# A change to a kernel

A Trainium2 kernel in raw Bass. Each change is traced through the code before it is run; then its result is given, and at the end why.

## The inputs

From the reference program:

~~~python
kernel_name = 'mk_seq_postln_d1_jaxref_r8_65ff3b'
~~~

The reference program's inputs, by name, type and shape:

~~~text
L0_attn_hidden_states: float32 [2, 1024, 128]
L0_attn_Wq: float32 [128, 128]
L0_attn_bq: float32 [128]
L0_attn_Wk: float32 [128, 128]
L0_attn_bk: float32 [128]
L0_attn_Wv: float32 [128, 128]
L0_attn_bv: float32 [128]
L0_ffn_ln1_g: float32 [128]
L0_ffn_ln1_b: float32 [128]
L0_ffn_ln2_g: float32 [128]
L0_ffn_ln2_b: float32 [128]
L0_ffn_wq: float32 [128, 128]
L0_ffn_bq: float32 [128]
L0_ffn_wk: float32 [128, 128]
L0_ffn_bk: float32 [128]
L0_ffn_wv: float32 [128, 128]
L0_ffn_bv: float32 [128]
L0_ffn_wo: float32 [128, 128]
L0_ffn_bo: float32 [128]
L0_ffn_gate_w: float32 [128, 8]
L0_ffn_gate_b: float32 [8]
L0_ffn_w1: float32 [8, 128, 512]
L0_ffn_b1: float32 [8, 512]
L0_ffn_w2: float32 [8, 512, 128]
L0_ffn_b2: float32 [8, 128]
~~~

## The kernel

This version passes the check below. Parts that the changes do not touch are left out, as marked.

~~~python
from contextlib import ExitStack
import numpy as np
import concourse.bass as bass
from concourse import mybir
ALU = mybir.AluOpType
ACT = mybir.ActivationFunctionType
AX_X = mybir.AxisListType.X
F32 = mybir.dt.float32
I32 = mybir.dt.int32
BF16 = mybir.dt.bfloat16
P = 128
B, SEQ, HS = 2, 1024, 128
H, D = 16, 8
BLK = 64
TT = SEQ // P
G = B * TT
E, F = 8, 512
FC = F // P
PAIRS = H // 2
UNITS = B * PAIRS
# ... lines 21 to 27 left out
SCALE = float(np.float32(1.0 / np.sqrt(D)))
EPS = 1e-5
ROOT_STEPS = 3
NQ = 4
ROWS6 = 6 * D
ROWS9 = ROWS6 + 3
# ... lines 34 to 40 stand in the diff
    return BLK * {0: 0, SEQ // BLK - 1: 1, 1: SEQ // BLK - 1}.get(i, i)
def heads_of(u):
    p, odd = divmod(u % PAIRS, 2)
    return 4 * p + odd, 4 * p + 2 + odd
class Layer:
# ... lines 46 to 56 stand in the diff
    L.kinds = ["full"]
# ... lines 58 to 75 stand in the diff
    def single_v(h, e, j, col):
        o = j // 2 * P
        return [(h, j % 2, e, (col, BLK), "upp", block_col(2 * j - 1) // P, o),
                (h, j % 2, e, (col, BLK), "low", block_col(2 * j + 2) // P, o + BLK)]
    t1, t6 = block_col(2) // P, block_col(13) // P
    first = [dict(n=512, mms=[(ALL, i * P, (t * P, P), (0, 1, 0, P)) for i, t in enumerate(range(4 * s, 4 * s + 4))])
             for s in range(2)]
    odd = dict(n=512, mms=[(ALL, 0, (0, P), (P, 4, 2 * P, P))])
    even = dict(n=512, mms=[(ALL, 0, (0, P), (2 * P, 3, 2 * P, P)),
# ... lines 85 to 87 left out
                            (UPP, 448, (block_col(1), BLK), (t7 + BLK, 1, 0, BLK))])
    own = dict(n=512, mms=[(ALL, (j - 1) * P, (j * P, P), (j * P, 1, 0, P)) for j in range(1, 5)])
    rest = dict(n=512, mms=[(ALL, (j - 5) * P, (j * P, P), (j * P, 1, 0, P)) for j in (5, 6)] +
# ... lines 91 to 96 stand in the diff
        dict(last=1, mms=both(lambda h: [(h, 0, 0, (0, P), "full", 0, 0), (h, 1, 1, (0, 512), "full", 0, 0)] +
                              [(h, 0, 0, (t * P, P), "full", t, 0) for t in range(1, 4)])),
        dict(last=3, mms=both(lambda h: [(h, 0, 2, (0, P), "full", 4, 0), (h, 1, 3, (384, BLK), "low", TT - 1, 384),
# ... lines 100 to 103 left out
        dict(last=4, mms=both(lambda h: [(h, j % 2, 4, ((j - 1) * P, P), "full", j, j // 2 * P) for j in range(1, 5)])),
        dict(last=5, mms=both(lambda h: [(h, j % 2, 5, ((j - 5) * P, P), "full", j, j // 2 * P) for j in (5, 6)] +
                              [x for a, b_ in ((1, 2), (3, 4))
                               for pair in zip(single_v(h, 5, a, 2 * P + (a - 1) * BLK),
                                               single_v(h, 5, b_, 2 * P + (b_ - 1) * BLK)) for x in pair])),
        dict(last=6, mms=both(lambda h: [x for pair in zip(single_v(h, 6, 5, 0), single_v(h, 6, 6, BLK)) for x in pair]))]
    L.kinds = ["full", "low", "upp"]
    return L
def mark_ends(L):
    flat = [(g, i, m[:2]) for g, gr in enumerate(L.av_groups) for i, m in enumerate(gr["mms"])]
    first, final = {}, {}
    for g, i, key in flat:
        first.setdefault(key, (g, i))
        final[key] = (g, i)
    for g, gr in enumerate(L.av_groups):
        gr["mms"] = [m + (first[m[:2]] == (g, i), final[m[:2]] == (g, i)) for i, m in enumerate(gr["mms"])]
    return L
QKV_STEPS = [("XT", 0, 0), ("XT", 1, 2)] + \
# ... lines 122 to 128 left out
NORM_STEPS = [("RES", 0, 0)] + [("SUM", (0, i), 4 + i) for i in range(TT // 2)] + [("ROOT", 0, 8)] + \
    [("SCALE", (0, i), 13 + i) for i in range(TT // 2)] + [("SUM", (1, i), 17 + i) for i in range(TT // 2)] + \
    [("ROOT", 1, 21)] + [("SCALE", (1, i), 26 + i) for i in range(TT // 2)] + [("AFFINE", 0, 29), ("AFFINE", 1, 32)]
POST_STEPS = [("CT", 0, 0), ("CT", 1, 2), ("WO", 0, 4), ("WO", 1, 6)] + \
# ... lines 133 to 202 stand in the diff
        def pb(name, shape, dt=F32):
            return ctx.enter_context(nc.psum_tensor(name, shape, dt))
        def sem(name):
            return ctx.enter_context(nc.semaphore(name))
        X = sb("X", [P, G, HS])
        X1 = sb("X1", [P, G, HS])
        CTX = sb("CTX", [P, TT, B, H * D])
        XT = sb("XT", [P, G * P])
        HN2 = sb("HN2", [P, G, ROW])
        VST = sb("VST", [P, TT, B, H * D])
        QS = sb("QS", [P, B, NSLOT, 2, SEQ], BF16)
        QKT = sb("QKT", [P, NQ, 2, SEQ], BF16)
        TQ = [sb(f"TQ{i}", [P, 512]) for i in range(4)]
        WRAW = sb("WRAW", [P, 3, HS])
        WQKV = sb("WQKV", [P, 3 * HS])
        WF = sb("WF", [P, 3 * HS])
        BQK = sb("BQK", [P, 2, 2])
        BV = sb("BV", [P, 2, HS])
        WO = sb("WO", [P, HS])
# ... lines 222 to 224 left out
        B1R = sb("B1R", [E * FC, P])
        IDF = sb("IDF", [P, P])
# ... lines 227 to 233 stand in the diff
        OS = sb("OS", [P, 512])
        RS = sb("RS", [P, 32])
# ... lines 236 to 263 left out
        XSB = QKT[:].rearrange("p i w t -> p (i w t)").bitcast(F32)[:, 0:SLOTS * ROW].rearrange("p (s n) -> p s n", n=ROW)
# ... lines 265 to 267 left out
        HT = [work[:, o + i * F:o + (i + 1) * F] for i in range(ROUND)]
# ... lines 269 to 271 left out
        WC = [free[:, (E + i) * WEXP:(E + i + 1) * WEXP] for i in range(2)] + \
# ... lines 273 to 275 left out
        ID1 = [sb(f"ID1{i}", [P, 1], mybir.dt.uint32) for i in range(ROUND)]
        MOE = CTX[:].rearrange("p t b c -> p (t b) c")
# ... lines 278 to 299 stand in the diff
        s_res = sem("s_res"); s_newton = sem("s_newton"); s_aff = sem("s_aff")
        s_woe = sem("s_woe"); s_oh = sem("s_oh"); s_xt = sem("s_xt"); s_xte = sem("s_xte")
        s_count = sem("s_count"); s_pos = sem("s_pos"); s_zero = sem("s_zero"); s_zeroed = sem("s_zeroed")
        s_tri = sem("s_tri"); s_jc = sem("s_jc"); s_we = sem("s_we"); s_scat = sem("s_scat")
        s_xs = [sem(f"s_xs{i}") for i in range(SLOTS // 8)]
        s_wc = sem("s_wc"); s_h = sem("s_h"); s_hte = sem("s_hte"); s_ids = sem("s_ids")
        s_y = sem("s_y"); s_ye = sem("s_ye"); s_id = sem("s_id")
        s_back = [sem(f"s_back{i}") for i in range(ROUND)]; s_moe = [sem(f"s_moe{b}") for b in range(B)]
        s_fin = sem("s_fin"); s_fin1 = sem("s_fin1")
# ... lines 309 to 329 stand in the diff
            w, half = k
            return 2 * half + (1 - w)
        def part(b, w, slot, half):
            return QS[:, b, slot, w, half * 512:(half + 1) * 512]
# ... lines 334 to 336 left out
        def root_steps(eng, ops, s, count, v, y, t):
            for i in range(ROOT_STEPS):
                for j, ins in enumerate((lambda: ops.tensor_tensor(t, y, y, ALU.mult),
# ... lines 340 to 342 left out
                    ins().then_inc(s, 1)
                    eng.wait_ge(s, count + 4 * i + j + 1)
        block = ctx.enter_context(nc.Block())
        @block.sync
        def _(sp):
# ... lines 348 to 366 left out
            sp.dma_start(GB[:], gate_b.partition_broadcast(P)).then_inc(s_small, 16)
            for i, v in enumerate((ln1_g, ln1_b, ln2_g, ln2_b, fbo)):
                sp.dma_start(ROWS[:, i, :], v.partition_broadcast(P)).then_inc(s_small, 16)
            sp.dma_start(B1R[:], b1.rearrange("e (c f) -> (e c) f", f=P)).then_inc(s_small, 16)
            sp.wait_ge(s_zero, 1)
# ... lines 372 to 374 left out
            def do(kind, li, u, k):
                v = UNITS * li + u
                if kind == "LOAD":
                    b = u // PAIRS
                    if u % PAIRS == 0:
                        if (li, b) == (0, 0):
                            sp.wait_ge(s_first, 4 * 3)
                        else:
                            sp.wait_ge(s_split4, 6 * 4 * (2 * li + b))
# ... lines 384 to 390 stand in the diff
                                     ).then_inc(s_load[v % NQ], 16)
                if kind == "MT":
                    wait_out(sp, (kind, li, u, k))
                    for h in range(2):
                        row = 64 * h + ROWS6
                        sp.dma_start(QKT[row:row + 3, v % NQ, 0, :].rearrange("s (t q) -> s t q", t=TT),
                                     MT[v % 2][h * 3 * TT:(h + 1) * 3 * TT, :]).then_inc(s_mrow[v % 2], 16)
            for act_ in ACTS:
                do(*act_)
            for i in range(NQ):
                sp.wait_ge(s_load[i], 32 * (2 * UNITS // NQ))
            sp.dma_start(WA[:, :, 0:F], w1.rearrange("e h f -> h e f")).then_inc(s_we, 16)
# ... lines 403 to 405 left out
            sp.dma_start(WA[:, :, B2_AT:B1_AT], b2.rearrange("e n -> (e n)").partition_broadcast(P)
                         .rearrange("p (e n) -> p e n", n=HS)).then_inc(s_we, 16)
# ... lines 408 to 429 left out
        def _(pool):
# ... lines 431 to 459 left out
            def do(kind, li, u, k):
                v = UNITS * li + u
                if kind == "PJQ" and (li, u) == (0, 0):
                    w, half = k
# ... lines 464 to 467 left out
                if kind in ("P0", "P1", "P2", "P3", "P4"):
                    w, half = k
                    i = piece(li, u, k)
                    c = 6 * (4 * (2 * li + u - 1) + i)
                    hi, mid, lo = (Q_HI, Q_MID, Q_LO) if w == 0 else (K_HI, K_MID, K_LO)
# ... lines 473 to 513 left out
                if kind == "V":
                    L, b = LAYERS[li], u // PAIRS
                    if u % PAIRS == 0:
                        wait_out(pool, ("PJV", li, b, 1))
                    wait(pool, s_av, before(NAV, v - 1))
                    h0 = heads_of(u)[0]
                    src = VST[:, :, b, :].rearrange("p t (r d) -> p t r d", d=D)[:, :, h0:h0 + 3:2, :]
                    for i, kd in enumerate(L.kinds):
# ... lines 522 to 536 stand in the diff
                    pool.wait_ge(s_split, c + 2)
                    nc.gpsimd.tensor_copy(m[:, :, 1, :], r).then_inc(s_split, 1)
                    pool.wait_ge(s_split, c + 3)
                    nc.gpsimd.tensor_tensor(m[:, :, 2, :], r, m[:, :, 1, :], ALU.subtract).then_inc(s_split, 1)
# ... lines 541 to 563 left out
                    pool.indirect_dma_start(out=YS, out_offset=bass.IndirectOffsetOnAxis(ap=ID1[i][:], axis=0),
                                            in_=YT[i], in_offset=None).then_inc(s_back[i], 16)
# ... lines 566 to 573 stand in the diff
            scaled = [False]
            def do(kind, li, u, k):
                v = UNITS * li + u
                if kind == "EXP" and not scaled[0]:
                    act.wait_ge(s_small, 16 * 12)
                    nc.scalar.mul(WF[:, 0:HS], WF[:, 0:HS], SCALE).then_inc(s_wready, 1)
# ... lines 580 to 622 stand in the diff
            with act.Fori(0, SLOTS // ROUND) as r:
                for i in range(ROUND):
# ... lines 625 to 628 left out
                    nc.scalar.copy(WC[i].unsqueeze(1), WA[:, bass.ds(e, 1), :]).then_inc(s_wc, 1)
# ... lines 630 to 635 left out
        def _(dve):
            chain = [0]
            def link(ins):
                chain[0] += 1
                ins.then_inc(s_dve, 1)
                dve.wait_ge(s_dve, chain[0])
            def step(ins):
                chain[0] += 1
                ins.then_inc(s_dve, 1)
# ... lines 645 to 651 left out
            def do(kind, li, u, k):
                v = UNITS * li + u
                if kind == "PJQ" and (li, u) == (0, 0):
                    w, half = k
# ... lines 656 to 663 stand in the diff
                    nc.vector.tensor_tensor(part(u, w, lo[0], half), TQ[i][:], part(u, w, mid[0], half),
                                            ALU.subtract).then_inc(s_first, 1)
                    nc.vector.tensor_copy(part(u, w, mid[1], half), part(u, w, mid[0], half)).then_inc(s_first, 1)
                if kind == "PJV":
                    if li == 1:
# ... lines 669 to 676 stand in the diff
                    if li == 1 and k[0] == 0:
                        dve.wait_ge(s_res, u + 1)
# ... lines 679 to 681 left out
                    wait(dve, s_norm, TT * n if k[0] == 0 else TT * n - TT + 2 * k[1] + 2)
                    tiles = (2 * k[1], 2 * k[1] + 1)
# ... lines 684 to 706 left out
                if kind == "AFFINE" and (li, u) == (2, 1):
                    dve.wait_ge(s_norm, TT * (4 + u) + 4 * k + 4)
                    xb = HN2[:, TT + 4 * k:TT + 4 * k + 4, 0:HS]
                    link(nc.vector.tensor_tensor(xb, xb, ROWS[:, 2:3, :].broadcast_to([P, 4, HS]), ALU.mult))
# ... lines 711 to 752 stand in the diff
                                            cells[:, :, 0:D].rearrange("p (t r) d -> p t r d", r=4),
                                            RS[:].rearrange("p (t r) -> p t r", r=4).unsqueeze(3).broadcast_to([P, TT, 4, D]),
                                            ALU.mult).then_inc(s_dread, 1)
            for act_ in ACTS:
                do(*act_)
            wait_out(dve, ("GATE", 2, 1, 0))
# ... lines 759 to 830 left out
            for b in range(B):
                g0, g1 = b * TT, (b + 1) * TT
# ... lines 833 to 845 left out
                nc.vector.tensor_scalar(NMR[:, g0:g1], NMR[:, g0:g1], -1.0, None, ALU.mult).then_inc(s_stat, 1)
# ... lines 847 to 850 left out
        @block.tensor
        def _(pe):
# ... lines 853 to 865 stand in the diff
                if n == 1:
                    return line[:, c0:c0 + width]
                cells = line.rearrange("r (c q) -> r c q", q=width)
                i, by = c0 // width, apart // width
                return cells[:, i:i + by * (n - 1) + 1:by, :]
            def spread(ps, of):
                return ps if of[1] == 1 else ps.rearrange("p (c q) -> p c q", c=of[1])
            def do(kind, li, u, k):
                v = UNITS * li + u
                if kind == "XT":
                    if li == 0:
                        pe.wait_ge(s_x[u], 16 * 5)
                    else:
                        pe.wait_ge(s_src, 2 * u + k + 1)
# ... lines 880 to 886 stand in the diff
                    if (li, u) == (1, 0):
                        pe.wait_ge(s_wready, 3)
                        pe.wait_ge(s_small, 16 * 12)
# ... lines 890 to 957 stand in the diff
                    if k == 0:
# ... lines 959 to 965 stand in the diff
                                        PR[:, (before(NX, v) + e) % RING, h, c0:c0 + cn],
                                        start=first and v % 2 == 0, stop=final and v % 2 == 1,
                                        skip_group_check=True, tile_position=(0, r))
                    ins.then_inc(s_av, 1)
                if kind == "MT":
# ... lines 971 to 987 stand in the diff
            pe.wait_ge(s_tri, 3)
            oh = OH[:].rearrange("p g e -> p (g e)")
            pe.matmul(PO[:, 0:G * E], TRI[:], oh, start=True, stop=True).then_inc(s_count, 1)
            pe.matmul(RB[0][:, 0:G * E], ONES[:], oh, start=True, stop=True).then_inc(s_count, 1)
            pe.matmul(RB[0][:, 2 * P:2 * P + 1], TRI[:], ONES[:, 0:1], start=True, stop=True).then_inc(s_count, 1)
            for q in range(SLOTS // 4):
                pe.wait_ge(s_xs[q // 2], 16)
                wait(pe, s_xte, q - 1)
                for t in range(4):
                    ins = pe.transpose(XB[q % 2][:, t * P:(t + 1) * P], XSB[:, 4 * q + t, 0:HS], IDF[:])
                ins.then_inc(s_xt, 1)
# ... lines 999 to 1002 left out
            with pe.Fori(0, SLOTS // ROUND) as r:
                for step_, i in MOE_ORDER:
                    n = r * ROUND + i
                    if step_ == "w1":
                        pe.wait_ge(s_wc, n + 1)
                        pe.wait_ge(s_hte, (n + 1) * FC)
                        for f in range(FC):
                            ins = pe.matmul(TB[i][:, f * P:(f + 1) * P], WC[i][:, f * P:(f + 1) * P],
                                            XST[:, bass.ds(n * P, P)], start=True, stop=True)
                        ins.then_inc(s_h, 1)
                    else:
                        pe.wait_ge(s_hte, (n + ROUND + 1) * FC)
                        pe.wait_ge(s_ye, n + 1)
                        for f in range(FC):
                            ins = pe.matmul(YB[i], HT[i][:, f * P:(f + 1) * P],
# ... lines 1018 to 1024 left out
def kernel(**inputs):
# ... lines 1026 to 1031 left out
    for name in _NAMES:
        a = _np.ascontiguousarray(inputs[name])
        arrays[f"in_{name}_dram"] = a
        args.append(nc.dram_tensor(f"in_{name}_dram", a.shape, _mybir.dt.from_np(a.dtype), kind="ExternalInput").ap())
    args.append(nc.dram_tensor("out_0_dram", (B, SEQ, HS), F32, kind="ExternalOutput").ap())
# ... lines 1037 to 1039 left out
~~~

## The check

Each version is built for the chip and then run in the instruction-level simulator with its race detector on. The run must end, and the outputs must be finite and agree with the reference within bounds. A version can fail by a data race, a semaphore race, a deadlock, NaN or inf, wrong values, a read of memory that it has not written, or a refusal by the build. The simulator fills memory that was never written with NaN and refuses most reads of bytes that still belong to an earlier tile. The race detector takes semaphore waits and drains, with what follows from them, as order. Queue order serves between TensorE's matmuls and transposes, except in the row-tile case below; on another engine it does not order a compute instruction's write after an earlier compute instruction's read, whatever the distance. It also counts as data races, when nothing orders them, two engines on one PSUM bank and 32-partition quadrant, reads included; two matmuls from different row tiles of one tiling mode into one bank and quadrant; and two Pool instructions in which different Q7 cores both read or both write the same 16 partitions, the cores being counted from each operand's start partition. A wait on an engine's compute instruction covers its earlier compute instructions. Most reads of SBUF or PSUM bytes last written under another tensor's name are refused, padding included.

## Change 1, to the kernel above

~~~diff
--- before.py
+++ after.py
@@ -34,7 +34,7 @@
 NSLOT = 6
 Q_HI, Q_MID, Q_LO = (0, 1, 2), (3, 4), (5,)
 K_HI, K_MID, K_LO = (0, 3, 5), (1, 4), (2,)
-NR = 3
+NR, NE = 2, 3
 RING = 8
 ALL, LOW, UPP = (0, P), (0, BLK), (BLK, P)
 def block_col(i):
@@ -46,11 +46,11 @@
     pass
 def full_layer():
     L = Layer()
-    L.max_steps = [dict(n=512, col=(k, t), mms=[(ALL, 0, (t * P, P), (k * 512, 1, 0, 512))])
-                   for t in range(TT) for k in range(2)]
-    L.halves = TT
+    L.max_acts = [dict(tiles=(t,), n=1024, mms=[(ALL, k * 512, (t * P, P), (k * 512, 1, 0, 512)) for k in range(2)])
+                  for t in range(TT)]
     L.exp_steps = [dict(n=512, mms=[(ALL, 0, (kt * P, P), (a * P, 4, 2 * P, P))])
                    for kt in range(TT) for a in range(2)]
+    L.exp_acts = [(2 * kt, 2 * kt + 1) for kt in range(TT)]
     L.av_groups = [dict(last=2 * kt + 1,
                         mms=[(h, a, 2 * kt + a, (0, 512), "full", kt, 0) for a in range(2) for h in range(2)])
                    for kt in range(TT)]
@@ -58,18 +58,17 @@
     return L
 def block_layer():
     L = Layer()
-    L.max_steps = [dict(n=512, col=(k, 0), mms=[(ALL, 0, (0, P), (k * 512, 1, 0, 512))]) for k in range(2)]
-    for j in range(1, TT - 1):
-        L.max_steps.append(dict(n=320, col=(0, j), mms=[
-            (ALL, 0, (j * P, P), (0, 2, j * P, P)),
-            (LOW, 2 * P, (j * P, BLK), (block_col(2 * j - 1), 1, 0, BLK)),
-            (UPP, 2 * P, (j * P + BLK, BLK), (block_col(2 * j + 2), 1, 0, BLK))]))
     t7 = (TT - 1) * P
-    L.max_steps.append(dict(n=256, col=(0, TT - 1), mms=[
+    L.max_acts = [dict(tiles=(0,), n=1024, mms=[(ALL, k * 512, (0, P), (k * 512, 1, 0, 512)) for k in range(2)])]
+    for j in range(1, TT - 1, 2):
+        L.max_acts.append(dict(tiles=(j, j + 1), n=320, mms=[m for i in (0, 1) for m in [
+            (ALL, 512 * i, ((j + i) * P, P), (0, 2, (j + i) * P, P)),
+            (LOW, 512 * i + 2 * P, ((j + i) * P, BLK), (block_col(2 * (j + i) - 1), 1, 0, BLK)),
+            (UPP, 512 * i + 2 * P, ((j + i) * P + BLK, BLK), (block_col(2 * (j + i) + 2), 1, 0, BLK))]]))
+    L.max_acts.append(dict(tiles=(TT - 1,), n=256, mms=[
         (ALL, 0, (t7, P), (0, 1, 0, P)),
         (LOW, P, (t7, BLK), (block_col(13), 1, 0, P)),
         (UPP, P, (t7 + BLK, BLK), (block_col(2), 2, block_col(1) - block_col(2), BLK))]))
-    L.halves = 1
     def single(j, col):
         return [(LOW, col, (block_col(2 * j + 2), BLK), (j * P + BLK, 1, 0, BLK)),
                 (UPP, col, (block_col(2 * j - 1), BLK), (j * P, 1, 0, BLK))]
@@ -91,6 +90,7 @@
                 [m for j in range(1, 5) for m in single(j, 2 * P + (j - 1) * BLK)])
     ends = dict(n=P, mms=[m for j in (5, 6) for m in single(j, (j - 5) * BLK)])
     L.exp_steps = [first[0], odd, first[1], even, own, rest, ends]
+    L.exp_acts = [(0, 1), (2, 3), (4, 5), (6,)]
     def both(f):
         return [x for pair in zip(f(0), f(1)) for x in pair]
     L.av_groups = [
@@ -133,70 +133,75 @@
     [("SUM", (0, i), 8 + i) for i in range(TT // 2)] + [("ROOT", 0, 12)] + \
     [("SCALE", (0, i), 17 + i) for i in range(TT // 2)] + [("AFFINE", 0, 20), ("AFFINE", 1, 23), ("NT", 0, 26),
                                                            ("NT", 1, 28), ("GATE", 0, 31)]
-MAX_LEN = (9.0, 20.5)
+UNIT_LEN = (9.0, 19.2)
 LEAD = 7.0
 START = 17.0
 def between(steps, li, b, t0, pace=1.0):
     return [(t0 + pace * t, 9, kind, li, b, k) for kind, k, t in steps]
 def plan(layers):
-    max_at, exp_at = [], []
+    beats, max_at = [], []
     t = START
     for v in range(2 * UNITS):
+        n = 2 * len(layers[v // UNITS].max_acts)
         max_at.append(t)
-        t += MAX_LEN[v // UNITS]
+        beats += [t + i * UNIT_LEN[v // UNITS] / n for i in range(n)]
+        t += UNIT_LEN[v // UNITS]
     max_at.append(t)
-    for v in range(2 * UNITS):
-        exp_at.append(max_at[v + 1] + LEAD)
-    exp_at.append(exp_at[-1] + 17.0)
-    acts = []
+    beats += [t + 1.1 * i for i in range(60)]
+    acts, exp_at, exp_end, i = [], [], [], 0
     for v in range(2 * UNITS):
         li, u = divmod(v, UNITS)
         L = layers[li]
-        n = len(L.max_steps)
-        pace = MAX_LEN[li] / n
-        acts += [(max_at[v] + m * pace, 3, "MAX", li, u, m) for m in range(n)]
+        n = 2 * len(L.max_acts)
+        acts += [(max_at[v] + j * UNIT_LEN[li] / n, 3, "MAX", li, u, divmod(j, 2)) for j in range(n)]
         acts += [(max_at[v] - (6.0 if u % PAIRS else 1.0), 7, "LOAD", li, u, 0)]
-        acts += [(max_at[v + 1] + 0.5, 2, "CB", li, u, 0), (max_at[v + 1] + 0.6, 2, "MS", li, u, 0),
-                 (max_at[v + 1] + 3.2, 4, "MT", li, u, 0)]
-        n = len(L.exp_steps)
-        pace = min((exp_at[v + 1] - exp_at[v]) / n, 1.6)
-        acts += [(exp_at[v] + e * pace, 1, "EXP", li, u, e) for e in range(n)]
-        acts += [(exp_at[v] + gr["last"] * pace + 2.6, 5, "AV", li, u, g) for g, gr in enumerate(L.av_groups)]
-        end = exp_at[v] + L.av_groups[-1]["last"] * pace + 2.6
-        acts += [((exp_at[v - 2] + (exp_at[v - 1] - exp_at[v - 2]) + 4.5) if v > 1 else 2.0 + v, 8, "V", li, u, 0)]
+        acts += [(max_at[v + 1] + 0.6, 2, "MS", li, u, 0), (max_at[v + 1] + 2.6, 2, "MT", li, u, 0)]
+        first = min(j for j, at in enumerate(beats) if at >= max_at[v + 1] + LEAD - 0.5)
+        i = max(i, first + first % 2)
+        exp_at.append(beats[i])
+        ready = {}
+        for j, steps in enumerate(L.exp_acts):
+            for h in (1, 0):
+                acts.append((beats[i], 4, "EXP", li, u, (j, h)))
+                i += 1
+            for e in steps:
+                ready[e] = beats[i + 1] + 0.4
+        acts += [(ready[gr["last"]], 5, "AV", li, u, g) for g, gr in enumerate(L.av_groups)]
+        exp_end.append(ready[L.av_groups[-1]["last"]] + 0.2)
         if u % 2:
-            acts += [(end + 0.5, 6, "OE", li, u // 2, 0), (end + 2.2, 6, "OT", li, u // 2, 0)]
+            acts += [(exp_end[v] + 0.5, 6, "OE", li, u // 2, 0), (exp_end[v] + 2.2, 6, "OT", li, u // 2, 0)]
+    for v in range(2 * UNITS):
+        li, u = divmod(v, UNITS)
+        acts += [(exp_end[v - 2] + 0.1 if v > 1 else 2.0 + v, 8, "V", li, u, 0)]
     acts += between(FIRST_STEPS, 0, 0, 0)
     acts += between(QKV_STEPS, 0, 1, START + 12, 1.1)
-    acts += between(NORM_STEPS, 1, 0, exp_at[PAIRS] + 4.5, 0.65)
-    acts += between(QKV_STEPS, 1, 0, exp_at[PAIRS] + 27, 0.8)
-    acts += between(NORM_STEPS, 1, 1, exp_at[UNITS] + 12, 1.5)
-    acts += between(QKV_STEPS, 1, 1, exp_at[UNITS] + 72, 1.5)
-    acts += between(POST_STEPS, 2, 0, exp_at[UNITS + PAIRS] + 10, 1.5)
-    acts += between(POST_STEPS, 2, 1, exp_at[2 * UNITS] + 100, 1)
+    acts += between(NORM_STEPS, 1, 0, exp_end[PAIRS - 1] + 2.5, 0.65)
+    acts += between(QKV_STEPS, 1, 0, exp_end[PAIRS - 1] + 25, 0.8)
+    acts += between(NORM_STEPS, 1, 1, exp_end[UNITS - 1] + 4, 1.5)
+    acts += between(QKV_STEPS, 1, 1, exp_end[UNITS - 1] + 64, 1.5)
+    acts += between(POST_STEPS, 2, 0, exp_end[UNITS + PAIRS - 1] + 4, 1.5)
+    acts += between(POST_STEPS, 2, 1, exp_end[2 * UNITS - 1] + 100, 1)
     acts.sort(key=lambda a: a[:2])
-    for kind in ("MAX", "EXP", "AV", "MT", "V", "OE", "OT", "LOAD"):
-        mine = [a[3:] for a in acts if a[2] == kind]
-        assert mine == sorted(mine), kind
     return [a[2:] for a in acts]
+BY_DVE = ("MAX", "MT", "OT", "PJV", "WO", "GATE")
 BY_ACT = ("XT", "CT", "NT", "PJQ")
-RINGED = ("MAX", "MT", "OT", "XT", "PJQ", "PJV", "CT", "WO", "NT", "GATE")
-def ring_table(acts):
-    table, order, count = {}, [], {"act": 0, "dve": 0}
-    for kind, li, u, k in acts:
-        if kind not in RINGED:
-            continue
-        for h in range(2 if kind == "MAX" else 1):
-            by = "act" if kind in BY_ACT and (kind, li, u) != ("PJQ", 0, 0) else "dve"
-            count[by] += 1
-            table[kind, li, u, k, h] = (len(order), by, count[by])
-            order.append((by, count[by]))
-    return table, order
+def ring_tables(acts, layers):
+    dve, act = {}, {}
+    for key in acts:
+        kind, li, u, k = key
+        if kind == "EXP":
+            for e in layers[li].exp_acts[k[0]]:
+                act[kind, li, u, (e, k[1])] = len(act)
+        elif kind in BY_DVE or key[:3] == ("PJQ", 0, 0):
+            dve[key] = len(dve)
+        elif kind in BY_ACT:
+            act[key] = len(act)
+    return dve, act
 def build(nc, x, Wq, bq, Wk, bk, Wv, bv, ln1_g, ln1_b, ln2_g, ln2_b, fwq, fbq, fwk, fbk, fwv, fbv, fwo, fbo,
           gate_w, gate_b, w1, b1, w2, b2, out):
     LAYERS = [mark_ends(block_layer()), mark_ends(full_layer())]
     ACTS = plan(LAYERS)
-    TABLE, ORDER = ring_table(ACTS)
+    DRING, ARING = ring_tables(ACTS, LAYERS)
     with ExitStack() as ctx:
         def sb(name, shape, dt=F32):
             return ctx.enter_context(nc.sbuf_tensor(name, shape, dt))
@@ -227,7 +232,7 @@
         IDB = sb("IDB", [P, P], BF16)
         VB = [sb(f"VB{i}", [P, 3, TT, 2, 32]) for i in range(2)]
         PR = sb("PR", [P, RING, 2, 512])
-        NM = [sb(f"NM{i}", [P, 2, 2, TT]) for i in range(2)]
+        NM = [sb(f"NM{i}", [P, 2, TT]) for i in range(2)]
         NRM = [sb(f"NRM{i}", [P, 2, TT]) for i in range(2)]
         MS = [sb(f"MS{i}", [P, 2, 3, TT], BF16) for i in range(2)]
         MT = [sb(f"MT{i}", [6 * TT, P], BF16) for i in range(2)]
@@ -278,22 +283,22 @@
         ZERO = work[:, 0:8 * ROW]
         XS = nc.dram_tensor("sorted_rows", (SLOTS * P, ROW), F32).ap()
         YS = nc.dram_tensor("results", (ROUND * P + G * P, HS), F32).ap()
-        EX = [pb(f"EX{i}", [P, 2, 512]) for i in range(2)]
-        RB = [pb(f"RB{i}", [P, 512]) for i in range(NR)]
+        EX = [pb(f"EX{i}", [P, 512]) for i in range(NE)]
+        RB = [pb(f"RB{i}", [P, 1024]) for i in range(NR)]
         PO = pb("PO", [P, 512])
-        YB = [EX[0][:, 0, 0:HS], EX[0][:, 1, 0:HS], EX[1][:, 0, 0:HS], EX[1][:, 1, 0:HS]]
-        TB = [RB[0], PO, RB[1], RB[2]]
-        XB = [EX[0][:, i, :] for i in range(2)]
+        YB = [EX[0][:, 0:HS], EX[1][:, 0:HS], EX[2][:, 0:HS], PO[:, 0:HS]]
+        TB = [RB[i][:, k * 512:(k + 1) * 512] for i in range(NR) for k in range(2)]
+        XB = [EX[i][:] for i in range(2)]
         s_x = [sem(f"s_x{b}") for b in range(B)]; s_w = sem("s_w"); s_b = sem("s_b")
         s_ones = sem("s_ones"); s_small = sem("s_small"); s_out = sem("s_out")
         s_ident = sem("s_ident"); s_init = sem("s_init"); s_const = sem("s_const"); s_rank = sem("s_rank")
         s_wt = sem("s_wt"); s_wready = sem("s_wready"); s_bscaled = sem("s_bscaled")
         s_src = sem("s_src")
-        s_fill = sem("s_fill"); s_dread = sem("s_dread"); s_aread = sem("s_aread")
+        s_dfill = sem("s_dfill"); s_dread = sem("s_dread"); s_afill = sem("s_afill"); s_aread = sem("s_aread")
         s_hi = sem("s_hi"); s_first = sem("s_first"); s_split4 = sem("s_split4")
         s_load = [sem(f"s_load{i}") for i in range(NQ)]
-        s_cb = sem("s_cb"); s_split = sem("s_split"); s_mrow = [sem(f"s_mrow{i}") for i in range(2)]
-        s_sc = sem("s_sc"); s_exp = sem("s_exp"); s_v = sem("s_v")
+        s_split = sem("s_split"); s_mrow = [sem(f"s_mrow{i}") for i in range(2)]
+        s_v = sem("s_v")
         s_av = sem("s_av"); s_oe = sem("s_oe"); s_rs = sem("s_rs")
         s_dve = sem("s_dve")
         s_var = sem("s_var"); s_stat = sem("s_stat"); s_norm = sem("s_norm")
@@ -309,21 +314,25 @@
         NX = [len(L.exp_steps) for L in LAYERS]
         NAV = [len(L.av_groups) for L in LAYERS]
         NKD = [len(L.kinds) for L in LAYERS]
-        NMX = [len(L.max_steps) for L in LAYERS]
+        LAST_MAX = [(len(L.max_acts) - 1, 1) for L in LAYERS]
+        LAST_EXP = [(len(L.exp_steps) - 1, 0) for L in LAYERS]
         def before(per, v):
             return per[0] * min(v, UNITS) + per[1] * max(v - UNITS, 0)
-        def ring(key, h=0):
-            return TABLE[key + (h,)][0]
         def wait(eng, s, value):
             if value > 0:
                 eng.wait_ge(s, value)
-        def wait_out(eng, key, h=0):
-            _, by, count = TABLE[key + (h,)]
-            eng.wait_ge(s_aread if by == "act" else s_dread, count)
-        def filled(eng, key, h=0):
-            n = ring(key, h)
-            eng.wait_ge(s_fill, n + 1)
-            return RB[n % NR]
+        def wait_out(eng, key):
+            if key in DRING:
+                eng.wait_ge(s_dread, DRING[key] + 1)
+            else:
+                eng.wait_ge(s_aread, ARING[key] + 1)
+        def wait_filled(eng, key):
+            if key in DRING:
+                eng.wait_ge(s_dfill, DRING[key] + 1)
+            else:
+                eng.wait_ge(s_afill, ARING[key] + 1)
+        def bank(key):
+            return RB[DRING[key] % NR] if key in DRING else EX[ARING[key] % NE]
         def av_group_of(li, e):
             return [i for i, gr in enumerate(LAYERS[li].av_groups) if gr["last"] >= e][0]
         def piece(li, b, k):
@@ -384,7 +393,8 @@
                     if v < NQ:
                         sp.wait_ge(s_ones, 2)
                     else:
-                        sp.wait_ge(s_sc, before(NX, v - NQ + 1))
+                        old = (v - NQ) // UNITS
+                        wait_filled(sp, ("EXP", old, (v - NQ) % UNITS, LAST_EXP[old]))
                     for h, head in enumerate(heads_of(u)):
                         sp.dma_start(QKT[64 * h:64 * h + ROWS6, v % NQ, :, :].rearrange("r w t -> r (w t)"),
                                      QS[head * D:(head + 1) * D, b, :, :, :].rearrange("d s w t -> d (s w t)")
@@ -522,15 +532,14 @@
                         lo, hi = {"full": ALL, "low": LOW, "upp": UPP}[kd]
                         nc.gpsimd.tensor_copy(VB[v % 2][lo:hi, i, :, :, 16 * (v % 2):16 * (v % 2) + D],
                                               src[lo:hi]).then_inc(s_v, 1)
-                        if lo == 0 and i + 1 < len(L.kinds) or lo:
+                        if len(L.kinds) > 1:
                             pool.wait_ge(s_v, before(NKD, v) + i + 1)
                 if kind == "MS":
-                    a, r, m = NM[v % 2][:, 0], NRM[v % 2][:], MS[v % 2]
+                    a, r, m = NM[v % 2][:], NRM[v % 2][:], MS[v % 2]
                     c = 4 * v
-                    pool.wait_ge(s_cb, v + 1)
+                    wait_out(pool, ("MAX", li, u, LAST_MAX[li]))
                     if v > 1:
-                        before2 = divmod(v - 2, UNITS)
-                        pool.wait_ge(s_fill, ring(("MT",) + before2 + (0,)) + 1)
+                        wait_filled(pool, ("MT",) + divmod(v - 2, UNITS) + (0,))
                     nc.gpsimd.tensor_copy(m[:, :, 0, :], a).then_inc(s_split, 1)
                     pool.wait_ge(s_split, c + 1)
                     nc.gpsimd.tensor_tensor(r, a, m[:, :, 0, :], ALU.subtract).then_inc(s_split, 1)
@@ -566,8 +575,8 @@
         @block.scalar
         def _(act):
             act.wait_ge(s_wt, 3)
-            nc.scalar.mul(WQKV[:, 0:HS], EX[0][:, 0, 0:HS], SCALE).then_inc(s_wready, 1)
-            nc.scalar.copy(WQKV[:, HS:3 * HS], EX[0][:, 0, HS:3 * HS]).then_inc(s_wready, 1)
+            nc.scalar.mul(WQKV[:, 0:HS], EX[2][:, 0:HS], SCALE).then_inc(s_wready, 1)
+            nc.scalar.copy(WQKV[:, HS:3 * HS], EX[2][:, HS:3 * HS]).then_inc(s_wready, 1)
             act.wait_ge(s_b, 16 * 6)
             nc.scalar.mul(BQK[:, :, 0:1], BQK[:, :, 0:1], SCALE).then_inc(s_bscaled, 1)
             act.wait_ge(s_bscaled, 1)
@@ -580,43 +589,47 @@
                     act.wait_ge(s_zeroed, 16 * (SLOTS // 8))
                     scaled[0] = True
                 if kind in ("XT", "CT", "NT"):
-                    ps = filled(act, (kind, li, u, k))
+                    ps = bank((kind, li, u, k))
+                    wait_filled(act, (kind, li, u, k))
                     q = 2 * u + k
                     nc.scalar.copy(XT[:, q * 512:(q + 1) * 512], ps[:]).then_inc(s_aread, 1)
                 if kind == "PJQ":
-                    ps = filled(act, (kind, li, u, k))
+                    ps = bank((kind, li, u, k))[:, 0:512]
+                    wait_filled(act, (kind, li, u, k))
                     w, half = k
                     i = piece(li, u, k)
                     bias = BQK[:, li, w:w + 1]
                     if (li, u) == (0, 0):
-                        nc.scalar.activation(part(u, w, (Q_HI, K_HI)[w][0], half), ps[:], ACT.Identity,
+                        nc.scalar.activation(part(u, w, (Q_HI, K_HI)[w][0], half), ps, ACT.Identity,
                                              bias=bias).then_inc(s_hi, 1)
                     else:
                         n = 4 * (2 * li + u - 1) + i
                         if n >= 4:
                             act.wait_ge(s_split4, 6 * (n - 4) + 4)
-                        nc.scalar.activation(TQ[i][:], ps[:], ACT.Identity, bias=bias).then_inc(s_aread, 1)
+                        nc.scalar.activation(TQ[i][:], ps, ACT.Identity, bias=bias).then_inc(s_aread, 1)
                 if kind == "EXP":
-                    L = LAYERS[li]
-                    n = L.exp_steps[k]["n"]
-                    e = before(NX, v) + k
-                    act.wait_ge(s_sc, e + 1)
-                    if e >= RING:
-                        old = e - RING
-                        ov = old // NX[0] if old < UNITS * NX[0] else UNITS + (old - UNITS * NX[0]) // NX[1]
-                        act.wait_ge(s_av, before(NAV, ov) + av_group_of(ov // UNITS, old - before(NX, ov)) + 1)
-                    nc.scalar.activation(PR[:, e % RING, :, 0:n], EX[e % 2][:, :, 0:n], ACT.Exp).then_inc(s_exp, 1)
+                    j, h = k
+                    for e in LAYERS[li].exp_acts[j]:
+                        n = LAYERS[li].exp_steps[e]["n"]
+                        at = before(NX, v) + e
+                        if at >= RING:
+                            old = at - RING
+                            ov = old // NX[0] if old < UNITS * NX[0] else UNITS + (old - UNITS * NX[0]) // NX[1]
+                            act.wait_ge(s_av, before(NAV, ov) + av_group_of(ov // UNITS, old - before(NX, ov)) + 1)
+                        key = (kind, li, u, (e, h))
+                        wait_filled(act, key)
+                        nc.scalar.activation(PR[:, at % RING, h, 0:n], bank(key)[:, 0:n], ACT.Exp).then_inc(s_aread, 1)
                 if kind == "OE":
                     pair = UNITS // 2 * li + u
                     act.wait_ge(s_av, before(NAV, 2 * pair + 2))
                     if pair:
-                        act.wait_ge(s_fill, ring(("OT",) + divmod(pair - 1, UNITS // 2) + (0,)) + 1)
+                        wait_filled(act, ("OT",) + divmod(pair - 1, UNITS // 2) + (0,))
                     nc.scalar.copy(OS[:], PO[:]).then_inc(s_oe, 1)
             for act_ in ACTS:
                 do(*act_)
             act.wait_ge(s_wt, 4)
             nc.scalar.copy(WA[:, :, B1_AT:WEXP],
-                           EX[1][:, 0, 0:E * FC].rearrange("p (e c) -> p e c", e=E)).then_inc(s_wready, 1)
+                           EX[2][:, 0:E * FC].rearrange("p (e c) -> p e c", e=E)).then_inc(s_wready, 1)
             act.wait_ge(s_pos, 3)
             act.wait_ge(s_wready, 4)
             act.wait_ge(s_we, 16 * (2 + FC))
@@ -656,8 +669,9 @@
                     i = piece(li, u, k)
                     hi, mid, lo = (Q_HI, Q_MID, Q_LO) if w == 0 else (K_HI, K_MID, K_LO)
                     dve.wait_ge(s_hi, i + 1)
-                    ps = filled(dve, (kind, li, u, k))
-                    nc.vector.scalar_tensor_tensor(TQ[i][:], ps[:], BQK[:, li, w:w + 1], part(u, w, hi[0], half),
+                    ps = bank((kind, li, u, k))[:, 0:512]
+                    wait_filled(dve, (kind, li, u, k))
+                    nc.vector.scalar_tensor_tensor(TQ[i][:], ps, BQK[:, li, w:w + 1], part(u, w, hi[0], half),
                                                    ALU.add, ALU.subtract).then_inc(s_dread, 1)
                     wait_out(dve, (kind, li, u, k))
                     link(nc.vector.tensor_copy(part(u, w, mid[0], half), TQ[i][:]))
@@ -669,8 +683,9 @@
                         dve.wait_ge(s_v, NKD[0] * PAIRS * (u + 1))
                     if (li, u, k) == (0, 0, 0):
                         dve.wait_ge(s_b, 16 * 6)
-                    ps = filled(dve, (kind, li, u, k))
-                    nc.vector.tensor_tensor(VST[:, 4 * k:4 * k + 4, u, :], ps[:].rearrange("p (t c) -> p t c", t=4),
+                    ps = bank((kind, li, u, k))[:, 0:512]
+                    wait_filled(dve, (kind, li, u, k))
+                    nc.vector.tensor_tensor(VST[:, 4 * k:4 * k + 4, u, :], ps.rearrange("p (t c) -> p t c", t=4),
                                             BV[:, li:li + 1, :].broadcast_to([P, 4, HS]), ALU.add).then_inc(s_dread, 1)
                 if kind == "SUM":
                     src, n = (X, X1)[k[0]], 2 * u + k[0]
@@ -711,42 +726,43 @@
                     nc.vector.tensor_tensor(xb, xb, ROWS[:, 3:4, :].broadcast_to([P, 4, HS]), ALU.add).then_inc(s_src, 1)
                 if kind == "WO":
                     g0 = u * TT + 4 * k
-                    ps = filled(dve, (kind, li, u, k))
-                    nc.vector.tensor_tensor(X[:, g0:g0 + 4, :], ps[:].rearrange("p (t c) -> p t c", t=4),
+                    ps = bank((kind, li, u, k))[:, 0:512]
+                    wait_filled(dve, (kind, li, u, k))
+                    nc.vector.tensor_tensor(X[:, g0:g0 + 4, :], ps.rearrange("p (t c) -> p t c", t=4),
                                             X1[:, g0:g0 + 4, :], ALU.add).then_inc(s_dread, 1)
                     wait_out(dve, (kind, li, u, k))
                     nc.vector.tensor_tensor(X[:, g0:g0 + 4, :], X[:, g0:g0 + 4, :],
                                             ROWS[:, 4:5, :].broadcast_to([P, 4, HS]), ALU.add).then_inc(s_woe, 1)
                 if kind == "GATE":
-                    ps = filled(dve, (kind, li, u, k))
+                    ps = bank((kind, li, u, k))
+                    wait_filled(dve, (kind, li, u, k))
                     nc.vector.tensor_tensor(LG[:, u * TT:(u + 1) * TT, :],
                                             ps[:, 0:TT * E].rearrange("p (g e) -> p g e", e=E),
                                             GB[:].unsqueeze(1).broadcast_to([P, TT, E]), ALU.add).then_inc(s_dread, 1)
                 if kind == "MAX":
-                    st = LAYERS[li].max_steps[k]
-                    kh, t = st["col"]
-                    for h in range(2):
-                        if k == 0 and h == 0:
-                            wait(dve, s_split, 4 * (v - 1))
-                        ps = filled(dve, (kind, li, u, k), h)
-                        nc.vector.tensor_reduce(NM[v % 2][:, kh, h, t:t + 1], ps[:, 0:st["n"]], AX_X, ALU.max,
-                                                negate=True).then_inc(s_dread, 1)
-                if kind == "CB":
-                    L = LAYERS[li]
-                    wait_out(dve, ("MAX", li, u, NMX[li] - 1), 1)
-                    m = NM[v % 2][:, :, :, 0:L.halves]
-                    nc.vector.tensor_tensor(m[:, 0], m[:, 0], m[:, 1], ALU.min).then_inc(s_cb, 1)
+                    m, h = k
+                    st = LAYERS[li].max_acts[m]
+                    if k == (0, 0):
+                        wait(dve, s_split, 4 * (v - 1))
+                    n, tiles = st["n"], st["tiles"]
+                    ps = bank((kind, li, u, k))
+                    ps = ps[:, 0:n] if len(tiles) == 1 else ps[:].rearrange("p (t c) -> p t c", t=2)[:, :, 0:n]
+                    wait_filled(dve, (kind, li, u, k))
+                    nc.vector.tensor_reduce(NM[v % 2][:, h, tiles[0]:tiles[-1] + 1], ps, AX_X, ALU.max,
+                                            negate=True).then_inc(s_dread, 1)
                 if kind == "MT":
-                    ps = filled(dve, (kind, li, u, k))
+                    ps = bank((kind, li, u, k))
+                    wait_filled(dve, (kind, li, u, k))
                     wait(dve, s_mrow[v % 2], 32 * (v // 2))
                     nc.vector.tensor_copy(MT[v % 2][:], ps[:].bitcast(BF16)[0:6 * TT, 0:P]).then_inc(s_dread, 1)
                 if kind == "OT":
                     pair = UNITS // 2 * li + u
                     b, p = divmod(u, PAIRS // 2)
-                    ps = filled(dve, (kind, li, u, k))
+                    ps = bank((kind, li, u, k))[:, 0:512]
+                    wait_filled(dve, (kind, li, u, k))
                     if pair:
                         wait_out(dve, ("OT",) + divmod(pair - 1, UNITS // 2) + (0,))
-                    cells = ps[:].rearrange("p (r d) -> p r d", d=16)
+                    cells = ps.rearrange("p (r d) -> p r d", d=16)
                     nc.vector.reciprocal(RS[:], cells[:, :, D]).then_inc(s_rs, 1)
                     dve.wait_ge(s_rs, pair + 1)
                     nc.vector.tensor_tensor(CTX[:, :, b, 4 * p * D:4 * (p + 1) * D].rearrange("p t (r d) -> p t r d", d=D),
@@ -853,13 +869,15 @@
             pe.wait_ge(s_ident, 2)
             pe.wait_ge(s_w, 16 * 3)
             for i in range(3):
-                pe.transpose(EX[0][:, 0, i * P:(i + 1) * P], WRAW[:, i, :], IDF[:]).then_inc(s_wt, 1)
-            def claim(key, h=0):
-                n = ring(key, h)
-                if n >= NR:
-                    by, count = ORDER[n - NR]
-                    pe.wait_ge(s_aread if by == "act" else s_dread, count)
-                return RB[n % NR]
+                pe.transpose(EX[2][:, i * P:(i + 1) * P], WRAW[:, i, :], IDF[:]).then_inc(s_wt, 1)
+            def claim(key):
+                if key in DRING:
+                    wait(pe, s_dread, DRING[key] - NR + 1)
+                else:
+                    wait(pe, s_aread, ARING[key] - NE + 1)
+                return bank(key)
+            def filling(key):
+                return s_dfill if key in DRING else s_afill
             def columns(v, h, w, rows, of):
                 c0, n, apart, width = of
                 line = QKT[64 * h:64 * h + rows, v % NQ, w, :]
@@ -880,7 +898,7 @@
                     ps = claim((kind, li, u, k))
                     for t in range(4):
                         ins = pe.transpose(ps[:, t * P:(t + 1) * P], X[:, u * TT + 4 * k + t, :], IDF[:])
-                    ins.then_inc(s_fill, 1)
+                    ins.then_inc(filling((kind, li, u, k)), 1)
                 if kind in ("PJQ", "PJV"):
                     if (li, u) == (0, 0):
                         pe.wait_ge(s_wready, 2)
@@ -890,68 +908,42 @@
                     W = (WQKV, WF)[li]
                     half = k[1] if kind == "PJQ" else k
                     wait_out(pe, ("XT", li, u, half))
-                    ps = claim((kind, li, u, k))
+                    ps = claim((kind, li, u, k))[:, 0:512]
                     g0 = u * TT + 4 * half
                     if kind == "PJQ":
-                        ins = pe.matmul(ps[:], W[:, k[0] * HS:(k[0] + 1) * HS], XT[:, g0 * P:(g0 + 4) * P],
+                        ins = pe.matmul(ps, W[:, k[0] * HS:(k[0] + 1) * HS], XT[:, g0 * P:(g0 + 4) * P],
                                         start=True, stop=True)
                     else:
                         for t in range(4):
                             ins = pe.matmul(ps[:, t * P:(t + 1) * P], XT[:, (g0 + t) * P:(g0 + t + 1) * P],
                                             W[:, 2 * HS:3 * HS], start=True, stop=True)
-                    ins.then_inc(s_fill, 1)
+                    ins.then_inc(filling((kind, li, u, k)), 1)
                 if kind == "CT":
                     wait_out(pe, ("OT", 1, PAIRS // 2 * (u + 1) - 1, 0))
                     ps = claim((kind, li, u, k))
                     for t in range(4):
                         ins = pe.transpose(ps[:, t * P:(t + 1) * P], CTX[:, 4 * k + t, u, :], IDF[:])
-                    ins.then_inc(s_fill, 1)
+                    ins.then_inc(filling((kind, li, u, k)), 1)
                 if kind == "WO":
                     wait_out(pe, ("CT", li, u, k))
                     ps = claim((kind, li, u, k))
                     for t in range(4):
                         g = u * TT + 4 * k + t
                         ins = pe.matmul(ps[:, t * P:(t + 1) * P], XT[:, g * P:(g + 1) * P], WO[:], start=True, stop=True)
-                    ins.then_inc(s_fill, 1)
+                    ins.then_inc(filling((kind, li, u, k)), 1)
                 if kind == "NT":
                     pe.wait_ge(s_src, 4 + 2 * u + k + 1)
                     ps = claim((kind, li, u, k))
                     for t in range(4):
                         ins = pe.transpose(ps[:, t * P:(t + 1) * P], HN2[:, u * TT + 4 * k + t, 0:HS], IDF[:])
-                    ins.then_inc(s_fill, 1)
+                    ins.then_inc(filling((kind, li, u, k)), 1)
                 if kind == "GATE":
                     wait_out(pe, ("NT", li, u, 1))
                     ps = claim((kind, li, u, k))
                     for t in range(TT):
                         g = u * TT + t
                         ins = pe.matmul(ps[:, t * E:(t + 1) * E], XT[:, g * P:(g + 1) * P], GW[:], start=True, stop=True)
-                    ins.then_inc(s_fill, 1)
-                if kind == "MAX":
-                    if k == 0:
-                        pe.wait_ge(s_load[v % NQ], 32 * (v // NQ + 1))
-                    st = LAYERS[li].max_steps[k]
-                    for h in range(2):
-                        ps = claim((kind, li, u, k), h)
-                        for (r0, r1), c, (l0, ln), of in st["mms"]:
-                            o = ps[r0:r1, c:c + of[1] * of[3]]
-                            ins = pe.matmul(spread(o, of), columns(v, h, 0, ROWS6, (l0, 1, 0, ln)),
-                                            columns(v, h, 1, ROWS6, of), start=True, stop=True)
-                        ins.then_inc(s_fill, 1)
-                if kind == "EXP":
-                    e = before(NX, v) + k
-                    if k == 0:
-                        pe.wait_ge(s_mrow[v % 2], 32 * (v // 2 + 1))
-                    if e == 0:
-                        pe.wait_ge(s_wready, 2)
-                    wait(pe, s_exp, e - 1)
-                    mms = LAYERS[li].exp_steps[k]["mms"]
-                    for i in range(len(mms)):
-                        for h in range(2):
-                            (r0, r1), c, (l0, ln), of = mms[i]
-                            o = EX[e % 2][r0:r1, h, c:c + of[1] * of[3]]
-                            ins = pe.matmul(spread(o, of), columns(v, h, 1, ROWS9, (l0, 1, 0, ln)),
-                                            columns(v, h, 0, ROWS9, of), start=True, stop=True)
-                    ins.then_inc(s_sc, 1)
+                    ins.then_inc(filling((kind, li, u, k)), 1)
                 if kind == "AV":
                     L = LAYERS[li]
                     gr = L.av_groups[k]
@@ -959,7 +951,7 @@
                         pe.wait_ge(s_v, before(NKD, v + 1))
                         if v % 2 == 0:
                             wait(pe, s_oe, v // 2)
-                    pe.wait_ge(s_exp, before(NX, v) + gr["last"] + 1)
+                    wait_out(pe, ("EXP", li, u, (gr["last"], 0)))
                     for h, a, e, (c0, cn), kd, t, o, first, final in gr["mms"]:
                         r = 64 * a + 32 * h
                         ins = pe.matmul(PO[r:r + 32, o:o + cn], VB[v % 2][:, L.kinds.index(kd), t, h, :],
@@ -971,17 +963,55 @@
                     pe.wait_ge(s_split, 4 * (v + 1))
                     ps = claim((kind, li, u, k))
                     pe.transpose(ps[:].bitcast(BF16)[0:6 * TT, 0:P], MS[v % 2][:].rearrange("p h s t -> p (h s t)"),
-                                 IDB[:]).then_inc(s_fill, 1)
+                                 IDB[:]).then_inc(s_dfill, 1)
                 if kind == "OT":
                     pe.wait_ge(s_oe, UNITS // 2 * li + u + 1)
                     ps = claim((kind, li, u, k))
                     for c in range(4):
                         ins = pe.transpose(ps[:, c * P:(c + 1) * P], OS[:, c * P:(c + 1) * P], IDF[:])
-                    ins.then_inc(s_fill, 1)
-            for act_ in ACTS:
-                do(*act_)
-            pe.wait_ge(s_exp, before(NX, 2 * UNITS))
-            pe.transpose(EX[1][:, 0, 0:E * FC], B1R[:], IDF[0:E * FC, 0:E * FC]).then_inc(s_wt, 1)
+                    ins.then_inc(s_dfill, 1)
+            def scores(mx, ex):
+                mms, xms = [], []
+                if mx:
+                    _, li, u, (m, h) = mx
+                    v = UNITS * li + u
+                    if (m, h) == (0, 0):
+                        pe.wait_ge(s_load[v % NQ], 32 * (v // NQ + 1))
+                    mms = LAYERS[li].max_acts[m]["mms"]
+                if ex:
+                    _, xli, xu, (j, xh) = ex
+                    xv = UNITS * xli + xu
+                    if (j, xh) == (0, 1):
+                        pe.wait_ge(s_mrow[xv % 2], 32 * (xv // 2 + 1))
+                    xms = [(e, i, mm) for e in LAYERS[xli].exp_acts[j]
+                           for i, mm in enumerate(LAYERS[xli].exp_steps[e]["mms"])]
+                for i in range(max(len(mms), len(xms))):
+                    if i < len(mms):
+                        ps = claim(mx) if i == 0 else bank(mx)
+                        (r0, r1), c, (l0, ln), of = mms[i]
+                        ins = pe.matmul(spread(ps[r0:r1, c:c + of[1] * of[3]], of), columns(v, h, 0, ROWS6, (l0, 1, 0, ln)),
+                                        columns(v, h, 1, ROWS6, of), start=True, stop=True)
+                        if i == len(mms) - 1:
+                            ins.then_inc(s_dfill, 1)
+                    if i < len(xms):
+                        e, n, ((r0, r1), c, (l0, ln), of) = xms[i]
+                        key = ("EXP", xli, xu, (e, xh))
+                        ps = claim(key) if n == 0 else bank(key)
+                        ins = pe.matmul(spread(ps[r0:r1, c:c + of[1] * of[3]], of), columns(xv, xh, 1, ROWS9, (l0, 1, 0, ln)),
+                                        columns(xv, xh, 0, ROWS9, of), start=True, stop=True)
+                        if i == len(xms) - 1 or xms[i + 1][0] != e:
+                            ins.then_inc(s_afill, 1)
+            for i, act_ in enumerate(ACTS):
+                kinds = [a[0] for a in ACTS[max(i - 1, 0):i + 2]]
+                if act_[0] == "MAX":
+                    scores(act_, ACTS[i + 1] if kinds[-1] == "EXP" and i + 1 < len(ACTS) else None)
+                elif act_[0] == "EXP":
+                    if kinds[0] != "MAX":
+                        scores(None, act_)
+                else:
+                    do(*act_)
+            pe.wait_ge(s_aread, len(ARING))
+            pe.transpose(EX[2][:, 0:E * FC], B1R[:], IDF[0:E * FC, 0:E * FC]).then_inc(s_wt, 1)
             pe.wait_ge(s_oe, UNITS)
             wait_out(pe, ("GATE", 2, 1, 0))
             pe.wait_ge(s_oh, 1)
~~~

### Trace

1. Hunks in order.
- Constants: `NR, NE = 2, 3`.
- Layers: `max_steps` becomes `max_acts` (tiles in pairs, n=1024/320/256). `exp_acts` is added and `halves` goes.
- `plan`: beats, half-unit MAX and EXP acts, CB removed, V/OE/OT/NORM/QKV/POST times moved.
- `ring_tables`: DRING on `RB`, ARING on `EX`.
- NM loses a dim. EX is 3×[P,512], RB 2×[P,1024]; YB, TB and XB are re-aliased.
- Semaphores: s_fill, s_cb, s_sc and s_exp give way to s_dfill, s_afill, s_dread and s_aread.
- SP LOAD wait, Pool V and MS waits, ACT, DVE and PE bodies, new `scores`, tail waits.

2. PSUM space. EX 3×2 KiB, RB 2×4 KiB, PO 2 KiB: 16 KiB, exactly eight banks. The full-layer MAX writes columns k*512..k*512+511, one bank per matmul. In the paired block act, tile i=1 writes 512–767 and 768–831, inside the second bank. Legal.

3. MAX values. `range(1, 7, 2)` gives tiles (1,2),(3,4),(5,6), with 0 and 7 alone: all eight NM columns are written. The old layer 1 took two 512-column results and a min of negated maxima; one negated max over 1024 is the same. The paired view `[:, :, 0:n]` reads 0–319 and 512–831, all written (256+64 on each partition half). Output [P,2] matches input [P,2,320]. A VectorE read across two banks is supported.

4. Does the RB ring protect its banks? Entry n waits s_dread ≥ n-1, so entries 0..n-2 are read. Entry 2 waits for 1 (entry 0), entry 3 for 2. Each DRING kind increments s_dread once: MAX, MT, PJV, WO, GATE, first PJQ, and OT on its second instruction. The first PJQ is also read by ScalarE; `dve.wait_ge(s_hi, i + 1)` precedes the DVE read, so s_dread covers both readers. Closed.

5. EX ring. Entry n waits s_aread ≥ n-2, so entry n-3 is read. Each EXP (e,h), XT, CT, NT and later PJQ increments once. Block unit order is (0,1),(1,1),(0,0),(1,0),(2,1)…; ACT uses the same nesting as `ring_tables`. PE emits `xms` in e order with one s_afill increment per e. Counts match.

6. Does hoisting EXP into the preceding MAX alter ring order? `scores(act_, ACTS[i + 1] ...)` takes only the adjacent act, and the EXP branch skips when `kinds[0]` is MAX. Nothing lies between, and the rings are separate. No EXP is emitted twice or dropped.

7. Row tiles. h=0 uses rows 0–50 and h=1 rows 64–114. The Trainium skill's PSUM page forbids two row tiles in one bank and quadrant at once. Each RB entry has one h, as does each EX entry; bank reuse passes through the reader's semaphore after the filling increment. MAX with h=0 beside EXP with h=1 goes RB against EX. Closed.

8. First use of EX[2]. Weight transposes go there and ACT reads them into WQKV, incrementing s_wready twice. ARING entry 2 has no claim wait. XT(0,0,·) take entries 0 and 1 and PJQ(0,0) is in DRING, so entry 2 is expected to be XT of batch 1 at START+12, though FIRST_STEPS is not shown. PE has by then run `pe.wait_ge(s_wready, 2)` for the first projections. The removed e==0 wait is covered.

9. Does AV see both heads? It waits on ("EXP", …, (last, 0)). For last=4 in act (4,5) the order is (4,1),(5,1),(4,0), so both heads of 4 are done. For last=1, (1,0) is the act's final entry. The full layer behaves like the latter.

10. PR ring deadlock? EXP at position `at` needs AV of at-8. Full layer: step 8 is act 4, starting at beat 8 of the unit; AV for act 0 is placed at beat 3 + 0.4. Block: step 1 of v needs group 0 of v-1, at beat 3.4 of that unit, while v starts 10 beats later. At v=16, step 0 needs step 6 of unit 14. All earlier on PE.

11. Beats. Block has 10 per unit with 8 used; full has 16 with 16 used, so no drift. Unit 14 starts at beat 8 of unit 15 and ends where unit 15 starts, beat 6 of unit 16. Per-unit counts are even, so parity holds. The tail needs about 6+16+2 of its 60 extra beats.

12. OE against the next even AV: full layer OE at 17 beats + 1.1 = 21.5, AV at 19 beats + 0.4 = 23.2. Block: 9.2 against 12.1. OE is first. RES at exp_end+2.5 follows OT at +2.2; the last AFFINE at 2.5+20.8=23.3 precedes XT at 25; for batch 1, 4+48=52 precedes 64.

13. Can the interleave itself deadlock? PE may stall in the EX claim before the MAX increment. ACT then needs older fills, AV groups and splits, and at its first EXP also `s_small` and `s_zeroed`; DVE may stand at this MAX, which no older act needs. The mrow wait needs MS and MT, at +0.6 and +2.6, against EXP at +6.5 or later. LOAD for unit 16 at 160 follows QKV(1,0), starting near 130 at pace 0.8; batch 1 has more room. V(v) at exp_end[v-2]+0.1 follows AV v-2 and precedes AV v.

14. LOAD overwrites slot v%4 after the fill of EXP v-4's (last,0). PE matmuls complete in order, so earlier EXP and MAX reads of that slot are finished, both heads included. MT rows follow on SP after this wait. Ordered.

15. NM and MS. DVE waits s_split 4*(v-1), meaning MS of v-2 is complete; Pool waits on MAX's last act and on the MT fill of v-2. With CB gone, its wait is replaced by `wait_out(pool, ("MAX", ...))`, which covers every NM write. The V condition gives the same waits: all three kinds in block, none in full.

16. Tail. `pe.wait_ge(s_aread, len(ARING))` frees all EX; B1R goes into EX[2]. YB[2] reuses EX[2] only after s_wc, later on ACT than the B1 copy. XB uses EX[0] and EX[1], already read. RB[0] follows the GATE read, the last DRING entry, and PO follows s_oe. YB[3]=PO comes after the scatter, which needs positions from PO. Each TB entry is its own bank; the hidden evacuations use these names and cannot be inspected.

17. No fault was found. The riskiest access is the half-head MAX/EXP interleave writing rotating banks; `wait(pe, s_aread, ARING[key] - NE + 1)` and its s_dread twin close it. What remains is the omitted step times and tail readers. The forecast is a pass.

Verdict before the run: it passes the check (chance of passing: 86 in 100).

### Result

The version passed the check. It also gave the right result on a Trainium2 chip.

## Why change 1 passed

A near version failed with a data race:

~~~text
PsumBankConflict: PSUM bank conflict (core 0): PE WRITE(EX0) and the earlier Activation READ(EX0) both use PSUM bank 0, partitions 0-31, and nothing orders them: the earlier instruction is Activation instruction #2 and engine PE is only synchronized with Activation instructions through #0.
Prior Instruction I-1255 : ACT TensorCopy out=[dt.float32@WQKV_set+128:[[384, 128], [1, 256]]] in=[dt.float32@EX0_set+128:[[512, 128], [1, 256]]]  update:S[s_wready]++1
[cut]
~~~

From that version to this one:

~~~diff
--- before.py
+++ after.py
@@ -576,6 +576,6 @@
         def _(act):
             act.wait_ge(s_wt, 3)
-            nc.scalar.mul(WQKV[:, 0:HS], EX[0][:, 0:HS], SCALE).then_inc(s_wready, 1)
-            nc.scalar.copy(WQKV[:, HS:3 * HS], EX[0][:, HS:3 * HS]).then_inc(s_wready, 1)
+            nc.scalar.mul(WQKV[:, 0:HS], EX[2][:, 0:HS], SCALE).then_inc(s_wready, 1)
+            nc.scalar.copy(WQKV[:, HS:3 * HS], EX[2][:, HS:3 * HS]).then_inc(s_wready, 1)
             act.wait_ge(s_b, 16 * 6)
             nc.scalar.mul(BQK[:, :, 0:1], BQK[:, :, 0:1], SCALE).then_inc(s_bscaled, 1)
@@ -630,5 +630,5 @@
             act.wait_ge(s_wt, 4)
             nc.scalar.copy(WA[:, :, B1_AT:WEXP],
-                           EX[1][:, 0:E * FC].rearrange("p (e c) -> p e c", e=E)).then_inc(s_wready, 1)
+                           EX[2][:, 0:E * FC].rearrange("p (e c) -> p e c", e=E)).then_inc(s_wready, 1)
             act.wait_ge(s_pos, 3)
             act.wait_ge(s_wready, 4)
@@ -870,5 +870,5 @@
             pe.wait_ge(s_w, 16 * 3)
             for i in range(3):
-                pe.transpose(EX[0][:, i * P:(i + 1) * P], WRAW[:, i, :], IDF[:]).then_inc(s_wt, 1)
+                pe.transpose(EX[2][:, i * P:(i + 1) * P], WRAW[:, i, :], IDF[:]).then_inc(s_wt, 1)
             def claim(key):
                 if key in DRING:
@@ -1012,5 +1012,5 @@
                     do(*act_)
             pe.wait_ge(s_aread, len(ARING))
-            pe.transpose(EX[1][:, 0:E * FC], B1R[:], IDF[0:E * FC, 0:E * FC]).then_inc(s_wt, 1)
+            pe.transpose(EX[2][:, 0:E * FC], B1R[:], IDF[0:E * FC, 0:E * FC]).then_inc(s_wt, 1)
             pe.wait_ge(s_oe, UNITS)
             wait_out(pe, ("GATE", 2, 1, 0))
~~~

The easiest break was at start-up, where the rotating banks `EX` also hold the first weight transposes. A claim is `wait(pe, s_aread, ARING[key] - NE + 1)` and `wait` skips values not above 0, so ring entries 0, 1 and 2 claim without waiting.

The near version put the weights in `EX[0]`. ACT instruction #2 of the message is `nc.scalar.copy(WQKV[:, HS:3 * HS], ...)`. PE then wrote EX0 while synchronised with ACT only through #0. The PE writer is cut from the message. It is likely the first XT of batch 0, which waits on `s_x` and not on `s_wready`.

This version reads and writes the weights in `EX[2]`. Its first ring user is entry 2, likely XT of batch 1. Before it PE executes `pe.wait_ge(s_wready, 2)` for the first projections, so both ACT reads are complete. `FIRST_STEPS` is left out, so that order rests on the pass.

The deciding rule is in the task's check and in the message: two engines on one bank and quadrant need an order. The Trainium skill's PSUM page adds that such a collision is a hardware error on trn2, with wrong reads. The near version on a chip: not run.

The trace in hindsight. Step 8 decided it: "ARING entry 2 has no claim wait", closed by `pe.wait_ge(s_wready, 2)`, the very hazard that the near version met at EX0. The closing step ranked the half-head interleave as riskier. 

Recounted: claims n-1 and n-2; 10 and 16 beats per unit; unit 16 step 0 needs position 104, step 6 of unit 14; OE 21.5 against AV 23.2, and 9.2 against 12.1; LOAD 160 against about 129.9.

Step 8 rested on the left-out `FIRST_STEPS`, step 16 on hidden tail readers and scatter order. The pass settles both for the simulator; the chip gave the right result.

To carry over. When a PSUM bank that held start-up data joins a rotating ring, check that the first ring users, whose claim wait is zero or negative, are ordered after the start-up reader by some other wait.
